# A change to a kernel

A Trainium2 kernel in raw Bass. Each change is traced through the code before it is run; then its result is given, and at the end why.

## The inputs

From the reference program:

~~~python
kernel_name = 'mk_gnn_resnorm_d2_gnn_r8_30dd6c'
~~~

The reference program's inputs, by name, type and shape:

~~~text
x: float32 [6250, 128]
src: int32 [106250]
dst: int32 [106250]
edge_attr_3: float32 [106250, 3]
edge_type_4: int32 [106250]
edge_weight: float32 [106250]
L0_gnn_W_up0: float32 [32, 32]
L0_gnn_W_up1: float32 [32, 32]
L0_gnn_mlp_w0: float32 [8, 64]
L0_gnn_mlp_b0: float32 [64]
L0_gnn_mlp_w1: float32 [64, 64]
L0_gnn_mlp_b1: float32 [64]
L0_gnn_mlp_w2: float32 [64, 128]
L0_gnn_mlp_b2: float32 [128]
L0_gnn_W_out0: float32 [64, 32]
L0_gnn_W_out1: float32 [64, 32]
L1_gnn_W1: float32 [4, 256, 128]
L1_gnn_b1: float32 [4, 128]
L1_gnn_W2: float32 [4, 128, 128]
L1_gnn_b2: float32 [4, 128]
L1_gnn_attn_w: float32 [4, 256]
L1_gnn_attn_b: float32 [4]
L1_gnn_w_ih: float32 [384, 128]
L1_gnn_w_hh: float32 [384, 128]
L1_gnn_b_ih: float32 [384]
L1_gnn_b_hh: float32 [384]
L1_gnn_ln_gamma: float32 [128]
L1_gnn_ln_beta: float32 [128]
~~~

## The kernel

This version passes the check below. Parts that the changes do not touch are left out, as marked.

~~~python
import concourse.bass as bass
from concourse import mybir
from concourse.alu_op_type import AluOpType as ALU
from contextlib import ExitStack
P = 128
N = 6250
E = 106250
H = 128
MUL = 32
NB = 8
T = 4
WIN = 32
TPS = 8
PPS = TPS // 2
SLOTS = 4
STEPS = -(-E // (P * TPS))
TILES = STEPS * TPS
LTILES = TILES + 2 * TPS
NT = -(-N // P)
NP = NT * P
NACC = NP + 16
NACC0 = NP + P
GRP = 7
NG = NT // GRP
PW = H + 1
HID = 64
ECH = 16
SPC = STEPS // (ECH // 2)
# ... lines 29 to 34 stand in the diff
f32, bf16 = mybir.dt.float32, mybir.dt.bfloat16
i32, u32 = mybir.dt.int32, mybir.dt.uint32
ACT = mybir.ActivationFunctionType
AX = mybir.AxisListType
def spread(ap, at, n):
    ap = ap.unsqueeze(at)
    shape = list(ap.shape)
    shape[at] = n
    return ap.to_broadcast(shape)
class Own:
    def __init__(self, eng, sem):
        self.eng, self.sem, self.n = eng, sem, 0
    def did(self, ins):
        self.n += 1
        ins.then_inc(self.sem, 1)
        return self.n
    def then(self, ins):
        self.eng.wait_ge(self.sem, self.did(ins))
class Mem:
    def __init__(self, nc, ctx):
        self.nc, self.ctx = nc, ctx
    def sb(self, name, shape, dt=f32):
        return self.ctx.enter_context(self.nc.sbuf_tensor(name, shape, dt))
    def ps(self, name, shape, dt=f32):
        return self.ctx.enter_context(self.nc.psum_tensor(name, shape, dt))
    def sem(self, name):
        return self.ctx.enter_context(self.nc.semaphore(name))
    def sems(self, name, n):
        return [self.sem(f"{name}{k}") for k in range(n)]
def build(nc, a, out):
    top = ExitStack()
    with top:
        m = Mem(nc, top)
        k = dict(
            acc=m.sb("acc", [P, T * NACC]),
            ident=m.sb("ident", [P, P]),
            iota=m.sb("iota", [P, P]),
            key=m.sb("key", [P, LTILES]),
            dloc=m.sb("dloc", [P, LTILES]),
            typef=m.sb("typef", [P, LTILES]),
            left=m.sb("left", [P, LTILES]),
            start=m.sb("start", [1, LTILES // 2], i32),
            n_left=m.sb("n_left", [1, 2], i32),
            zero=m.sb("zero", [P, 512]),
# ... lines 79 to 84 stand in the diff
            q_idx=nc.dram_tensor("q_idx_d", [P, LTILES], u32).ap(),
            key_row=nc.dram_tensor("key_row_d", [STEPS + 2, TPS * P], bf16).ap(),
            x1=nc.dram_tensor("x1_d", [NP, H], f32).ap(),
            x1_t=nc.dram_tensor("x1_t_d", [P, NP], f32).ap(),
            p_tab=nc.dram_tensor("p_tab_d", [NP * T, PW], f32).ap(),
            q_tab=nc.dram_tensor("q_tab_d", [NACC * T, PW], f32).ap(),
        )
# ... lines 92 to 102 left out
        leftover1(nc, k, dram, later, out)
def layer0_weights(nc, m):
    return dict(
        w0=m.sb("w0", [2 * NB, P]), b0=m.sb("b0", [P, 1]),
        w1=m.sb("w1", [P, P]), b1=m.sb("b1", [P, 1]),
        w2=m.sb("w2", [P, 2 * P]),
        b2=m.sb("b2", [3, 4 * P], bf16), ones=m.sb("ones", [3, P], bf16),
# ... lines 110 to 115 stand in the diff
        out_a=m.sb("out_a", [P, MUL]), out_b=m.sb("out_b", [P, MUL]), att=m.sb("att", [P, 2, T]),
        att_b=m.sb("att_b", [P, T]), w_p=m.sb("w_p", [P, T, PW]), w_q=m.sb("w_q", [P, T, PW]),
        bias_q=m.sb("bias_q", [P, T, PW]),
    )
def update_weights(nc, m):
    return dict(
        w2=m.sb("w2_1", [P, T, H]), b2=m.sb("b2_1", [P, H]), w_ih=m.sb("w_ih", [P, 3 * H]),
# ... lines 123 to 125 left out
def load_later(e, a, w, sem):
    pairs = []
    for c in range(3):
        rows = slice(MUL * c, MUL * (c + 1))
        pairs += [(w["out_a"][rows, :], a["W_out1"][MUL:2 * MUL, :]), (w["out_b"][rows, :], a["W_out1"][0:MUL, :])]
    pairs += [(w["out_a"][3 * MUL:P, :], a["W_out0"][0:MUL, :]), (w["out_b"][3 * MUL:P, :], a["W_out0"][MUL:2 * MUL, :])]
    for part, tab in enumerate((w["w_p"], w["w_q"])):
        rows = slice(H * part, H * (part + 1))
# ... lines 134 to 141 left out
    for to, source in pairs:
        e.dma_start(to, source).then_inc(sem, 16)
    return len(pairs)
def split3(e, own, src, hi, mid, lo, rest):
    own.then(e.tensor_copy(hi, src))
    own.then(e.tensor_tensor(rest, src, hi, ALU.subtract))
    own.then(e.tensor_copy(mid, rest))
    own.then(e.tensor_tensor(rest, rest, mid, ALU.subtract))
    own.then(e.tensor_copy(lo, rest))
def prepare(nc, a, k, dram, w):
    with ExitStack() as ctx:
        m = Mem(nc, ctx)
        acc = k["acc"]
# ... lines 155 to 169 stand in the diff
        over_i, over_r = m.sb("over_i", [P, 1], i32), m.sb("over_r", [P, 1])
        p_idx, q_idx = src_i[:].bitcast(u32), dst_i[:].bitcast(u32)
# ... lines 172 to 216 stand in the diff
                    e.dma_start(w["w0"][NB * half:NB * (half + 1), lo:hi], a["mlp_w0"]).then_inc(ld_w, 16)
                    e.dma_start(w["w1"][lo:hi, lo:hi], a["mlp_w1"]).then_inc(ld_w, 16)
# ... lines 219 to 343 stand in the diff
                own.then(e.tensor_tensor(dst_r.rearrange(by_pair, q=PPS), dst_r.bitcast(i32).rearrange(by_pair, q=PPS),
# ... lines 345 to 409 stand in the diff
    return [e.alloc_register(f"{tag}_start{p}") for p in range(PPS)]
# ... lines 411 to 429 stand in the diff
    return e.matmul(ps_h[:], w["w0"][:], emb, start=True, stop=True)
def layer0_mlp3(e, w, h2, ps_w):
    for bank in range(2):
        e.matmul(ps_w[:, 4 * bank:4 * bank + 4, :], w["ones"][:], w["b2"][:], start=True, stop=False)
    for t in range(PPS):
        last = e.matmul(ps_w[:, 2 * t:2 * t + 2, :], h2[:, t * P:(t + 1) * P], w["w2"][:], start=False,
                        stop=t % 2 == 1)
    return last
class Messages:
# ... lines 439 to 442 left out
        self.cols = [self.msg[:, b, :].rearrange("p (t i m) -> p t i m", t=TPS, m=MUL) for b in range(2)]
# ... lines 444 to 455 left out
    def by_component(self, e, tile, y):
        for c in range(3):
            last = e.activation(self.cols[1][:, tile, c, :], self.ws[:, tile, :], ACT.Copy, scale=y[:, c:c + 1])
        return last
    def tile(self, t, b):
        return self.msg[:, b, t * H:(t + 1) * H]
# ... lines 462 to 477 stand in the diff
        later_ld, iota_ok = m.sem("later_ld"), m.sem("iota_ok")
        IOTA = 3
        src_v = a["src"].bitcast(u32)
        with nc.Block() as block:
            @block.sync
            def _(e):
                def load_idx(j, u):
                    e.dma_start(idx[:, u, :], src_v[:, bass.ds(j * TPS, TPS)]).then_inc(idx_in[u], 16)
                def load_emb(j, h):
# ... lines 487 to 494 stand in the diff
                with e.Fori(0, STEPS // SLOTS - 1) as i:
                    for u in range(SLOTS):
                        load_emb(i * SLOTS + u, u % 2)
                        e.wait_ge(landed[u], i * (16 * TPS) + 16 * TPS)
                        load_idx(i * SLOTS + (u + SLOTS), u)
                for j in range(STEPS - SLOTS, STEPS + 1):
                    load_emb(j, j % 2)
                e.wait_ge(later_ld, 16 * n_later)
                for h in range(2):
# ... lines 504 to 510 stand in the diff
                    e.wait_ge(mm, value)
                    e.activation(out[:], ps[:], ACT.Silu, bias=bias[:]).then_inc(ok, 1)
                def components(j, h, tiles):
                    for t in tiles:
                        last = msgs[h].by_component(e, t, w["y"][:, bass.ds(j * TPS + t, 1), :]
                                                    .rearrange("p t c -> p (t c)"))
# ... lines 517 to 529 left out
            def _(e):
                def first(h, emb_value):
                    e.wait_ge(emb_in[h], emb_value)
                    layer0_mlp1(e, w, emb[:, h, :], ps_h1).then_inc(h1_mm, 1)
# ... lines 534 to 550 left out
                e.sem_inc(acc_own, 2)
                e.sem_inc(plain_ok, 1)
# ... lines 553 to 565 left out
            def _(e):
                acc = k["acc"][:, 0:2 * NACC0].rearrange("p (b n) -> p b n", b=2)
# ... lines 568 to 571 left out
                def add(j, h):
                    e.load([reg], w["start"][0:1, bass.ds(j * PPS, 1)])
                    at = acc[:, :, bass.ds(e.snap(reg, min_val=0, max_val=N), P)]
                    e.wait_ge(sum_mm, j + 1)
                    e.wait_ge(acc_own, j + 2)
                    e.tensor_tensor(at, at, ps_a[:, h, 0:2, :], ALU.add).then_inc(acc_own, 1)
                def messages(i, u, before):
# ... lines 579 to 581 left out
                    e.wait_ge(landed[u], i * (16 * TPS) + 16 * TPS)
# ... lines 583 to 590 left out
                    e.sem_inc(used, 1)
# ... lines 592 to 598 left out
                e.sem_inc(used, SLOTS)
                e.tensor_copy(ps_a[:, :, IOTA, :], spread(k["iota"][:, 0:P], 1, 2)).then_inc(iota_ok, 1)
# ... lines 601 to 608 left out
                e.wait_ge(acc_own, STEPS + 2)
class Turns:
    def __init__(self, turn, gate):
        self.turn, self.gate = turn, gate
    def length(self, plan):
        return sum(x[0] * self.length(x[1]) if isinstance(x[0], int) else 1 for x in plan)
    def emit(self, e, name, plan, done=0, index=()):
        for x in plan:
# ... lines 617 to 622 left out
            else:
                who, work = x
                if who == name:
                    e.wait_ge(self.turn, done + 1)
                    e.sem_inc(self.gate, 1)
                    work(e, index).then_inc(self.turn, 1)
                done = done + 1
def run_if_left(nc, k, m, layer, plan):
    turns = Turns(m.sem("turn"), m.sem("turn_gate"))
    with nc.Block() as block:
        def part(name):
            def run(e):
                flag = e.alloc_register(f"left{layer}_{name}")
                e.load([flag], k["n_left"][0:1, layer:layer + 1])
                with e.If_ne(flag, 0):
                    if name == "sync":
                        e.sem_inc(turns.turn, 1)
# ... lines 640 to 644 left out
def arrived(e, sem, value, turn_nop):
    e.wait_ge(sem, value)
    e.sem_inc(turn_nop, 1)
    return e.nop()
def gather_all(e, idx, table, buf, sem):
    for t in range(TPS):
        e.indirect_dma_start(out=buf[:, t, :], out_offset=None, in_=table,
                             in_offset=bass.IndirectOffsetOnAxis(ap=idx[:, t:t + 1], axis=0)).then_inc(sem, 16)
def leftover0(nc, a, k, dram, w):
    with ExitStack() as ctx:
        m = Mem(nc, ctx)
        idx, emb = m.sb("idx_l", [P, TPS], u32), m.sb("emb_l", [2 * NB, HALF])
        gx, msgs = m.sb("gx_l", [P, TPS, H]), Messages(m, "_l")
# ... lines 658 to 662 left out
        acc = k["acc"][:, 0:2 * NACC0].rearrange("p (b n) -> p b n", b=2)
        wt, x = tiles_of(ps_w[:]), tiles_of(gx[:])
        def load(e, index):
            j, = index
            e.dma_start(emb[:], dram["emb"][bass.ds(j, 1)].rearrange("s r n -> (s r) n")).then_inc(in_l, 16)
            e.dma_start(idx[:], src_v[:, bass.ds(j * TPS, TPS)]).then_inc(in_l, 16)
            return arrived(e, in_l, j * 32 + 32, nop)
# ... lines 670 to 684 left out
            return e.tensor_tensor(hot[:], spread(k["iota"][:, 0:P], 1, TPS), spread(at_node[:], 2, P),
                                   ALU.is_equal)
# ... lines 687 to 691 left out
        def add(e, index):
            at = acc[:, :, bass.ds(index[1] * P, P)]
# ... lines 694 to 707 left out
def leftover1(nc, k, dram, w, out):
    with ExitStack() as ctx:
        m = Mem(nc, ctx)
        idx, idx_q = m.sb("idx_r", [P, TPS], u32), m.sb("idx_rq", [P, TPS], u32)
# ... lines 712 to 718 left out
        acc = k["acc"][:].rearrange("p (t n) -> p t n", t=T)
        x_t, agg, gate_r, gate_z, cand, diff, x_row, row = (m.sb(n + "_r", [P, P]) for n in (
            "x_t", "agg", "gate_r", "gate_z", "cand", "diff", "x_row", "row"))
        b_rz, stats, mv, rstd = (m.sb(n + "_r", [P, c]) for n, c in (("b_rz", 2), ("stats", 6), ("mv", 2), ("rstd", 1)))
        def load(e, index):
            j, = index
            cols = bass.ds(j * TPS, TPS)
            e.dma_start(idx[:], dram["p_idx"][:, cols]).then_inc(in_r, 16)
            e.dma_start(idx_q[:], dram["q_idx"][:, cols]).then_inc(in_r, 16)
            return arrived(e, in_r, j * 32 + 32, nop)
# ... lines 729 to 732 left out
        def add_rows(e, index):
            cols = bass.ds(index[0] * TPS, TPS)
            e.tensor_copy(at_node[:], k["left"][:, cols])
            for to in (sc_t, of_type):
                e.tensor_tensor(to[:], spread(k["iota"][:, 0:T], 1, TPS), spread(k["typef"][:, cols], 2, T),
                                ALU.is_equal)
# ... lines 739 to 744 left out
            return e.tensor_tensor(hot_n[:], spread(k["iota"][:, 0:P], 1, TPS), spread(at_node[:], 2, P),
                                   ALU.is_equal)
# ... lines 747 to 755 left out
        def add(e, index):
            at = acc[:, :, bass.ds(index[1] * P, P)]
# ... lines 758 to 787 left out
        def store(e, index):
            e.dma_start(out[bass.ds(index[0] * P, P), :], row[:]).then_inc(out_r, 16)
            return arrived(e, out_r, index[0] * 16 + 16, nop)
# ... lines 791 to 831 left out
        x_in, x1 = m.sb("x_in1", [P, GRP, H]), m.sb("x1", [P, GRP, H])
        x1_t = m.sb("x1_t", [P, GRP * P])
        sums = m.sb("sums", [P, 2, GRP * P])
        zero = m.sb("zero_b", [P, GRP * P])
        p_buf, q_buf = m.sb("p_buf", [P, GRP, T * PW]), m.sb("q_buf", [P, GRP, T * PW])
        stats, mv, rstd = m.sb("stats", [P, GRP, 6]), m.sb("mv", [P, GRP, 2]), m.sb("rstd", [P, GRP])
        ps_o, ps_t = m.ps("ps_o", [P, 8, P]), m.ps("ps_t1", [P, 8, P])
        ps_p, ps_q = m.ps("ps_p", [P, 2, 512]), m.ps("ps_q", [P, 2, 512])
        w_clear, w_ok, x_ld, x_used, o_mm, sum_ok, var_ok, root_ok, x1_ok, gate = (
            m.sem(n + "_b") for n in ("w_clear", "w_ok", "x_ld", "x_used", "o_mm",
                                      "sum_ok", "var_ok", "root_ok", "x1_ok", "gate"))
# ... lines 843 to 847 left out
        x_g = a["x"].rearrange("(t p) f -> p t f", p=P)
# ... lines 849 to 888 left out
                def load(g):
                    e.wait_ge(x_used, g + 1)
                    e.sem_inc(gate, 1)
                    e.dma_start(x_in[:], x_g[:, bass.ds(g * GRP, GRP), :]).then_inc(x_ld, 16)
# ... lines 893 to 1039 left out
        last = e.tensor_scalar(out[:, t, :], x[:, t, :], mv[:, t, 0:1], rstd[:, t:t + 1],
                               ALU.subtract, ALU.mult)
    return last
def edges1(nc, k, dram, later, out):
    with ExitStack() as ctx:
# ... lines 1045 to 1048 left out
        idx = m.sb("idx1", [P, SLOTS, TPS], u32)
# ... lines 1050 to 1062 left out
        iota, part = ps_row[:, 2 * PPS * WIN:2 * PPS * WIN + P], ps_row[:, 3 * P:3 * P + 1]
        idx_in, landed = m.sems("idx_in1", SLOTS), m.sems("landed1", SLOTS)
        win_in, row_in = m.sems("win_in", 2), m.sems("row_in", 2)
        (used, gate, hot_ok, hx_ok, e_mm, pre_ok, score_ok, hid_ok, sc_ok, sum_mm, acc_own, score_own, zero_ok) = (
            m.sem(n + "_1") for n in ("used", "gate", "hot_ok", "hx_ok", "e_mm", "pre_ok", "score_ok", "hid_ok",
                                      "sc_ok", "sum_mm", "acc_own", "score_own", "zero_ok"))
        w2, b2, w_ih, w_hh, b_ih, b_hh, gamma, beta = (later[n] for n in (
            "w2", "b2", "w_ih", "w_hh", "b_ih", "b_hh", "gamma", "beta"))
        b_rz = m.sb("b_rz1", [P, 2])
        x_t, agg, gate_r, gate_z, cand, diff = (m.sb(n + "_v", [P, UN]) for n in (
            "x_t", "agg", "gate_r", "gate_z", "cand", "diff"))
# ... lines 1074 to 1081 left out
        acc = k["acc"][:].rearrange("p (t n) -> p t n", t=T)
# ... lines 1083 to 1088 left out
        with nc.Block() as block:
# ... lines 1090 to 1095 left out
            def load_idx(e, j, u):
                e.dma_start(idx[:, u, :], dram["p_idx"][:, bass.ds(j * TPS, TPS)]).then_inc(idx_in[u], 16)
# ... lines 1098 to 1114 left out
                def store(g, n):
                    e.wait_ge(y_ok, g + 1)
                    e.dma_start(out_g[:, bass.ds(g * (UN // P), n // P), :], mid[:, 0:n // P, :]).then_inc(y_st, 16)
# ... lines 1118 to 1147 left out
            def _(e):
                regs = start_registers(e, "window_a")
                def rows(j, h):
                    for q, mine in enumerate(groups):
# ... lines 1152 to 1154 left out
                        for t in range(mine.start, mine.stop):
                            last = e.activation(hid[:, h, t, 0:H], hid[:, h, t, 0:H], ACT.Relu,
                                                scale=score[:, h, t:t + 1])
# ... lines 1158 to 1209 left out
            def _(e):
                def receivers(h, q):
                    mine = groups[q]
                    for t in range(mine.start, mine.stop):
                        at = (t - mine.start) * PW
# ... lines 1215 to 1292 left out
            def _(e):
# ... lines 1294 to 1299 left out
                                    spread(k["dloc"][:, tiles], 2, WIN), ALU.is_equal)
                    e.tensor_tensor(hot_t[:, h], spread(iota[:, 0:T], 1, TPS),
                                    spread(k["typef"][:, tiles], 2, T), ALU.is_equal)
# ... lines 1303 to 1305 left out
                def adds(j, h):
                    starts = run_starts(e, k, j, regs)
                    e.wait_ge(sum_mm, j + 1)
                    for p in range(PPS):
                        at = acc[:, :, bass.ds(starts[p], WIN)]
# ... lines 1311 to 1317 left out
                def edge_rows(i, u, before):
# ... lines 1319 to 1329 left out
                    e.sem_inc(used, 1)
# ... lines 1331 to 1339 left out
                def moments(g, n, at):
# ... lines 1341 to 1343 left out
                    e.wait_ge(own_n, g * OWN_N + (at + 1))
                    e.sem_inc(gate_v, 1)
# ... lines 1346 to 1348 left out
                    e.wait_ge(own_n, g * OWN_N + (at + 2))
                    e.tensor_scalar(rstd[:], mv[:, :, 1], LN_EPS, None, ALU.add).then_inc(var_ok, 1)
                def normalise(g, n, c, by_pool):
                    e.wait_ge(root_ok, g * 2 + (c + 1))
                    if not by_pool:
                        e.reciprocal(rstd[:], rstd[:]).then_inc(rec_ok, 1)
# ... lines 1355 to 1359 left out
                def candidate(g, n):
                    e.wait_ge(rz_ok, g * 2 + 2)
                    e.wait_ge(hi_mm, g + 1)
                    e.scalar_tensor_tensor(cand[:, 0:n], ps_u[:, 0, 0:n], b_hh[:, 2:3], gate_r[:, 0:n], ALU.add,
                                           ALU.mult).then_inc(own_f, 1)
                    e.wait_ge(own_f, g * OWN_F + 1)
                    e.tensor_tensor(cand[:, 0:n], cand[:, 0:n], ps_u[:, 0, UN:UN + n], ALU.add).then_inc(cand_ok, 1)
                def blend(g, n):
                    e.wait_ge(tanh_ok, g + 1)
                    e.wait_ge(xt_ld, g * 16 + 16)
                    e.tensor_tensor(diff[:, 0:n], x_t[:, 0:n], cand[:, 0:n], ALU.subtract).then_inc(own_f, 1)
                    e.tensor_tensor(cand[:, 0:n], cand[:, 0:n], x_t[:, 0:n], ALU.add).then_inc(xt_used, 1)
                    e.wait_ge(own_f, g * OWN_F + 2)
                    e.tensor_tensor(diff[:, 0:n], diff[:, 0:n], gate_z[:, 0:n], ALU.mult).then_inc(own_f, 1)
# ... lines 1374 to 1383 left out
                def residual(g, n, by_pool=False):
                    rows = mid[:, 0:n // P, :]
                    normalise(g, n, 0, by_pool).then_inc(own_n, 1)
                    e.wait_ge(own_n, g * OWN_N + 3)
                    e.tensor_tensor(rows, rows, spread(gamma[:], 1, n // P), ALU.mult).then_inc(own_n, 1)
                    e.wait_ge(xr_ld, g * 16 + 16)
                    e.wait_ge(own_n, g * OWN_N + 4)
                    e.tensor_tensor(rows, rows, x_row[:, 0:n // P, :], ALU.add).then_inc(xr_used, 1)
                    e.wait_ge(xr_used, g + 2)
                    e.tensor_tensor(rows, rows, spread(beta[:], 1, n // P), ALU.add).then_inc(res_ok, 1)
# ... lines 1394 to 1410 left out
                e.sem_inc(used, SLOTS)
                e.tensor_copy(iota, k["iota"][:, 0:P]).then_inc(iota_ok, 1)
                e.tensor_copy(part, k["part"][:]).then_inc(iota_ok, 1)
# ... lines 1414 to 1421 left out
                for s in (acc_own, score_own):
                    e.sem_inc(s, 1)
# ... lines 1424 to 1430 left out
                for s in (acc_own, score_own):
                    e.wait_ge(s, STEPS * PPS + 1)
# ... lines 1433 to 1458 left out
def lay_out(np, inputs):
    def flat(v, fill, n):
        v = np.asarray(v)
        pad = np.full((n - v.shape[0],) + v.shape[1:], fill, v.dtype)
        return np.concatenate([v, pad])
    def by_partition(v, tiles):
        v = v.reshape(tiles, P, *v.shape[1:]).swapaxes(0, 1)
        return np.ascontiguousarray(v)
    dst = flat(inputs["dst"], N, LTILES * P)
    length = flat(inputs["edge_weight"], 0.0, TILES * P).reshape(ECH // 2, SPC, PPS, 2, P)
# ... lines 1469 to 1474 stand in the diff
        "start": dst[::2 * P].reshape(1, LTILES // 2),
        "dst_row": dst[:(STEPS + 2) * TPS * P].reshape(STEPS + 2, TPS * P),
        "type_row": flat(inputs["edge_type_4"], 0, LTILES * P)[:(STEPS + 2) * TPS * P].reshape(STEPS + 2, TPS * P),
        "vec": by_partition(flat(inputs["edge_attr_3"], 0.0, TILES * P), TILES),
        "length": length.transpose(0, 3, 1, 2, 4).reshape(ECH, SPC * HALF),
        "mlp_b0": inputs[L0 + "mlp_b0"].reshape(HID, 1),
# ... lines 1481 to 1496 left out
~~~

## The check

Each version is built for the chip and then run in the instruction-level simulator with its race detector on. The run must end, and the outputs must be finite and agree with the reference within bounds. A version can fail by a data race, a semaphore race, a deadlock, NaN or inf, wrong values, a read of memory that it has not written, or a refusal by the build. The simulator fills memory that was never written with NaN and refuses most reads of bytes that still belong to an earlier tile. The race detector takes semaphore waits and drains, with what follows from them, as order. Queue order serves between TensorE's matmuls and transposes, except in the row-tile case below; on another engine it does not order a compute instruction's write after an earlier compute instruction's read, whatever the distance. It also counts as data races, when nothing orders them, two engines on one PSUM bank and 32-partition quadrant, reads included; two matmuls from different row tiles of one tiling mode into one bank and quadrant; and two Pool instructions in which different Q7 cores both read or both write the same 16 partitions, the cores being counted from each operand's start partition. A wait on an engine's compute instruction covers its earlier compute instructions. Most reads of SBUF or PSUM bytes last written under another tensor's name are refused, padding included.

## Change 1, to the kernel above

~~~diff
--- before.py
+++ after.py
@@ -29,6 +29,7 @@
 HALF = P * TPS // 2
 LN_EPS = 1e-5
 FAR = 1.0e6
+OUT_OF_RANGE = 1024.0
 UN = 2 * P
 UNITS = 23
 LAST = UN * UNITS
@@ -79,6 +80,7 @@
             part=m.sb("part", [P, 1]),
         )
         dram = dict(
+            length=nc.dram_tensor("length_d", [ECH, SPC * HALF], f32).ap(),
             emb=nc.dram_tensor("emb_d", [STEPS + 3, 2 * NB, HALF], f32).ap(),
             node0=nc.dram_tensor("node0_d", [NP, H], f32).ap(),
             p_idx=nc.dram_tensor("p_idx_d", [P, LTILES], u32).ap(),
@@ -110,6 +112,8 @@
         y=m.sb("y", [P, TILES, 3]),
         dloc=m.sb("dloc0", [P, LTILES]), left=m.sb("left0", [P, LTILES]),
         start=m.sb("start0", [1, LTILES // 2], i32),
+        idx=m.sb("idx0", [P, SLOTS, TPS], u32), gx=m.sb("gx0", [P, SLOTS, TPS, H]),
+        idx_in=m.sems("idx_in", SLOTS), landed=m.sems("landed", SLOTS),
     )
 def between_weights(nc, m):
     return dict(
@@ -155,15 +159,12 @@
         cols = SPC * HALF
         at = 2 * NACC0
         emb = acc[:, at:at + cols]
-        mask = m.sb("mask", [P, cols], bf16)
         vec = acc[:, at + cols:at + cols + 3 * TILES].rearrange("p (t c) -> p t c", c=3)
         vec2 = acc[:, at + cols + 3 * TILES:at + cols + 6 * TILES].rearrange("p (t c) -> p t c", c=3)
-        EARLY = 3
         spans = [slice(lo * HALF, hi * HALF) for lo, hi in ((0, SPC // 2), (SPC // 2, SPC))]
         src_i, dst_i, type_i = (m.sb(n, [P, LTILES], i32) for n in ("src_i", "dst_i", "type_i"))
         start_i = m.sb("start_i", [P, LTILES // 2], i32)
-        dstf, srcf = (m.sb(n, [P, LTILES]) for n in ("dstf", "srcf"))
-        hit = srcf
+        dstf, hit = (m.sb(n, [P, LTILES]) for n in ("dstf", "hit"))
         startf = m.sb("startf", [P, LTILES // 2])
         over = m.sb("over", [P, LTILES // 2 + 2 * PPS])
         past = over[:, PPS:PPS + LTILES // 2]
@@ -172,45 +173,47 @@
         n_hit, one = m.sb("n_hit", [P, 2]), m.sb("one", [P, 1])
         norm2 = m.sb("norm2", [P, TILES])
         rows, row = STEPS + 2, TPS * P
+        keys = 2 * row + PPS + row // 2
+        scratch = keys + 2 * TILES
+        length, beyond = (acc[:, keys + n * TILES:keys + (n + 1) * TILES] for n in range(2))
         dst_r, type_r = (acc[0:rows, n * row:(n + 1) * row] for n in range(2))
         start_r = acc[0:rows, 2 * row:2 * row + PPS]
-        key_r = acc[0:rows, 2 * row + PPS:2 * row + PPS + row // 2].bitcast(bf16)
+        key_r = acc[0:rows, 2 * row + PPS:keys].bitcast(bf16)
         ld_row, row_ok, row_st = m.sem("ld_row"), m.sem("row_ok"), m.sem("row_st")
         centre_i, centre = m.sb("centre_i", [P, 1], i32), m.sb("centre", [P, 1])
-        b2f = m.sb("b2f", [3, P])
-        b2_hi, b2_mid, b2_lo = (m.sb(n, [3, P], bf16) for n in ("b2_hi", "b2_mid", "b2_lo"))
+        b2f, b2_of = m.sb("b2f", [3, 4, P]), m.sb("b2_of", [3, 3])
+        b2_parts = [m.sb(n, [3, 4 * P], bf16) for n in ("b2_hi", "b2_mid", "b2_lo")]
         w_up = m.sb("w_up", [P, P])
-        x_in = m.sb("x_in", [P, 2, GRP, H])
-        x_t = m.sb("x_t", [P, GRP * P])
-        tab = m.sb("tab", [P, GRP, H])
-        ps_t = m.ps("ps_t", [P, 8, P])
-        ps_m = m.ps("ps_m", [P, 8, P])
+        XT = GRP * P
+        x_t = [w["gx"][:, u].rearrange("p t f -> p (t f)")[:, 0:XT] for u in range(SLOTS)]
+        tab = m.sb("tab", [P, 2, GRP, H])
+        ps_m = m.ps("ps_m", [P, 2, 8, P])
         ps_n = m.ps("ps_n", [1, 2])
-        ld_edge, ld_len, ld_vec, ld_w, ld_up, ld_b2 = (m.sem(n) for n in (
-            "ld_edge", "ld_len", "ld_vec", "ld_w", "ld_up", "ld_b2"))
-        ld_x = m.sems("ld_x", 2)
+        ld_len, ld_dst, ld_type, ld_src, ld_start, ld_wide, ld_vec, ld_w, ld_up, ld_b2 = (m.sem(n) for n in (
+            "ld_len", "ld_dst", "ld_type", "ld_src", "ld_start", "ld_wide", "ld_vec", "ld_w", "ld_up", "ld_b2"))
+        ld_x = m.sems("ld_x", SLOTS)
         clear_ok, up_clear, w_clear, gate = (m.sem(n) for n in ("clear_ok", "up_clear", "w_clear", "gate"))
         v_own, s_own, g_own = (m.sem(n) for n in ("v_own", "s_own", "g_own"))
-        clip_ok, exp_ok, emb_ok, norm_ok, root_ok, hits_ok, count_ok, idx_ok, split_ok = (m.sem(n) for n in (
-            "clip_ok", "exp_ok", "emb_ok", "norm_ok", "root_ok", "hits_ok", "count_ok", "idx_ok", "split_ok"))
-        emb_st, stored, tr_ok, xt_ok, mm_ok, tab_ok, tab_st = (m.sem(n) for n in (
-            "emb_st", "stored", "tr_ok", "xt_ok", "mm_ok", "tab_ok", "tab_st"))
+        len_ok, len_st, exp_ok, norm_ok, root_ok, hits_ok, count_ok, idx_ok = (m.sem(n) for n in (
+            "len_ok", "len_st", "exp_ok", "norm_ok", "root_ok", "hits_ok", "count_ok", "idx_ok"))
+        emb_st, stored, mm_ok, tab_ok, tab_st = (m.sem(n) for n in ("emb_st", "stored", "mm_ok", "tab_ok", "tab_st"))
         with nc.Block() as block:
             @block.sync
             def _(e):
+                e.dma_start(length, a["length"].rearrange("r (a c) -> (r a) c", c=TILES)).then_inc(ld_len, 16)
+                e.dma_start(dst_i[:], a["dst"]).then_inc(ld_dst, 16)
+                e.dma_start(start_i[:], a["start"].to_broadcast([P, LTILES // 2])).then_inc(ld_start, 16)
+                e.dma_start(w["start"][:], a["start"]).then_inc(ld_start, 16)
+                for u in range(SLOTS):
+                    e.dma_start(w["idx"][:, u, :], a["src"].bitcast(u32)[:, u * TPS:(u + 1) * TPS])\
+                        .then_inc(w["idx_in"][u], 16)
+                e.wait_ge(len_ok, 1)
+                e.dma_start(dram["length"].rearrange("r (a c) -> (r a) c", c=TILES), length).then_inc(len_st, 16)
+                e.dma_start(vec, a["vec"]).then_inc(ld_vec, 16)
+                e.wait_ge(len_st, 16)
                 for q in range(ECH):
                     e.dma_start(emb[NB * q:NB * q + NB, :],
-                                a["length"][q:q + 1, :].to_broadcast([NB, cols])).then_inc(ld_len, 16)
-                e.dma_start(dst_i[:], a["dst"]).then_inc(ld_edge, 16)
-                e.dma_start(start_i[:], a["start"].to_broadcast([P, LTILES // 2])).then_inc(ld_edge, 16)
-                e.dma_start(type_i[:], a["type"]).then_inc(ld_edge, 16)
-                e.dma_start(src_i[:], a["src"]).then_inc(ld_edge, 16)
-                e.dma_start(w["start"][:], a["start"]).then_inc(ld_edge, 16)
-                e.dma_start(vec, a["vec"]).then_inc(ld_vec, 16)
-                e.dma_start(dst_r.bitcast(i32), a["dst_row"]).then_inc(ld_row, 16)
-                e.dma_start(type_r.bitcast(i32), a["type_row"]).then_inc(ld_row, 16)
-                e.dma_start(start_r.bitcast(i32), a["start"].rearrange("o (j q) -> (o j) q", q=PPS))\
-                    .then_inc(ld_row, 16)
+                                dram["length"][q:q + 1, :].to_broadcast([NB, cols])).then_inc(ld_wide, 16)
                 e.wait_ge(w_clear, 3)
                 for half in range(2):
                     lo, hi = HID * half, HID * (half + 1)
@@ -219,125 +222,146 @@
                     e.dma_start(w["w2"][lo:hi, P * half:P * (half + 1)], a["mlp_w2"]).then_inc(ld_w, 16)
                     e.dma_start(w["b0"][lo:hi, :], a["mlp_b0"]).then_inc(ld_w, 16)
                     e.dma_start(w["b1"][lo:hi, :], a["mlp_b1"]).then_inc(ld_w, 16)
-                e.dma_start(b2f[:], a["mlp_b2"].to_broadcast([3, P])).then_inc(ld_b2, 16)
+                for tile in range(4):
+                    e.dma_start(b2f[:, tile, :], a["mlp_b2"].to_broadcast([3, P])).then_inc(ld_b2, 16)
+                e.dma_start(type_i[:], a["type"]).then_inc(ld_type, 16)
+                e.dma_start(src_i[:], a["src"]).then_inc(ld_src, 16)
+                e.dma_start(dst_r.bitcast(i32), a["dst_row"]).then_inc(ld_row, 16)
+                e.dma_start(type_r.bitcast(i32), a["type_row"]).then_inc(ld_row, 16)
+                e.dma_start(start_r.bitcast(i32), a["start"].rearrange("o (j q) -> (o j) q", q=PPS))\
+                    .then_inc(ld_row, 16)
+                e.wait_ge(clear_ok, 1)
+                for s in range(3):
+                    e.dma_start(dram["emb"][STEPS + s], k["zero"][0:2 * NB, :]).then_inc(stored, 16)
                 for n, span in enumerate(spans):
-                    e.wait_ge(emb_ok, n + 1)
+                    e.wait_ge(exp_ok, n + 1)
                     first, steps = span.start // HALF, (span.stop - span.start) // HALF
                     for g in range(ECH // 2):
                         at_step = SPC * g + first
                         e.dma_start(dram["emb"][at_step:at_step + steps].rearrange("s r n -> r s n"),
                                     emb[2 * NB * g:2 * NB * (g + 1), span].rearrange("r (s n) -> r s n", s=steps))\
                             .then_inc(emb_st, 16)
-                e.wait_ge(clear_ok, 1)
-                for s in range(3):
-                    e.dma_start(dram["emb"][STEPS + s], k["zero"][0:2 * NB, :]).then_inc(stored, 16)
                 e.wait_ge(row_ok, 1)
                 e.dma_start(dram["key_row"], key_r).then_inc(row_st, 16)
-                e.wait_ge(idx_ok, 2)
+                e.wait_ge(idx_ok, 1)
                 e.dma_start(dram["p_idx"], p_idx).then_inc(stored, 16)
                 e.dma_start(dram["q_idx"], q_idx).then_inc(stored, 16)
-                e.wait_ge(split_ok, 1)
-                for r, part in enumerate((b2_hi, b2_mid, b2_lo)):
-                    for tile in range(4):
-                        e.dma_start(w["b2"][r:r + 1, P * tile:P * (tile + 1)], part[r:r + 1, :])\
-                            .then_inc(stored, 16)
-                e.wait_ge(stored, 16 * (3 + 2 + 12))
+                e.wait_ge(stored, 16 * (3 + 2))
                 e.wait_ge(emb_st, 16 * ECH)
                 e.wait_ge(ld_w, 16 * 10)
             @block.scalar
             def _(e):
+                def load(g):
+                    e.dma_start(x_t[g % SLOTS], a["x_t"][:, g * XT:(g + 1) * XT]).then_inc(ld_x[g % SLOTS], 16)
+                load(0)
                 e.wait_ge(up_clear, 1)
                 e.dma_start(w_up[0:MUL, 0:MUL], a["W_up0"]).then_inc(ld_up, 16)
                 for c in range(3):
                     e.dma_start(w_up[MUL + c:MUL + c + 3 * (MUL - 1) + 1:3, MUL * (c + 1):MUL * (c + 2)],
                                 a["W_up1"]).then_inc(ld_up, 16)
-                def node_table(g):
-                    e.wait_ge(tr_ok, g + 1)
-                    e.activation(x_t[:].rearrange("p (t n) -> p t n", t=GRP), ps_t[:, 0:GRP, :], ACT.Copy)\
-                        .then_inc(xt_ok, 1)
+                for g in range(1, SLOTS):
+                    load(g)
+                for g in range(NG):
                     e.wait_ge(mm_ok, g + 1)
-                    if not isinstance(g, int):
-                        e.wait_ge(tab_st, g * 16)
-                    e.activation(tab[:], ps_m[:, 0:GRP, :], ACT.Copy, scale=float(MUL) ** -0.5)\
+                    if g + SLOTS < NG:
+                        load(g + SLOTS)
+                    if g >= 2:
+                        e.wait_ge(tab_st, 16 * (g - 1))
+                    e.activation(tab[:, g % 2], ps_m[:, g % 2, 0:GRP, :], ACT.Copy, scale=float(MUL) ** -0.5)\
                         .then_inc(tab_ok, 1)
-                node_table(0)
-                with e.Fori(1, EARLY) as g:
-                    node_table(g)
-                e.wait_ge(g_own, 3)
+                e.wait_ge(norm_ok, 1)
+                e.activation(norm2[:], norm2[:], ACT.Sqrt).then_inc(root_ok, 1)
+                e.wait_ge(ld_wide, 16 * ECH)
                 for n, span in enumerate(spans):
-                    e.wait_ge(clip_ok, n + 1)
                     e.activation(emb[:, span], emb[:, span], ACT.Square, bias=centre[:], scale=float(NB - 1))\
                         .then_inc(s_own, 1)
+                for n, span in enumerate(spans):
                     e.wait_ge(s_own, n + 1)
                     e.activation(emb[:, span], emb[:, span], ACT.Exp, scale=-0.5).then_inc(exp_ok, 1)
-                e.wait_ge(norm_ok, 1)
-                e.activation(norm2[:], norm2[:], ACT.Sqrt).then_inc(root_ok, 1)
-                with e.Fori(EARLY, NG) as g:
-                    node_table(g)
             @block.gpsimd
             def _(e):
                 own = Own(e, g_own)
                 e.memset(w_up[:], 0.0).then_inc(up_clear, 1)
-                own.then(e.memset(k["ident"][:], 0.0))
-                own.then(e.affine_select(out=k["ident"][:], in_=k["ident"][:], compare_op=ALU.not_equal,
-                                         fill=1.0, base=0, pattern=[[-1, P]], channel_multiplier=1))
                 own.then(e.iota(centre_i[:], pattern=[[0, 1]], base=0, channel_multiplier=1))
                 own.then(e.iota(over_i[:], pattern=[[0, 1]], base=1, channel_multiplier=1))
                 own.then(e.iota(over[:], pattern=[[UN, LTILES // (2 * SLOTS * PPS) + 1], [0, SLOTS * PPS]],
                                 base=-2 * UN, channel_multiplier=0, allow_small_or_imprecise_dtypes=True))
-                e.iota(k["part"][:], pattern=[[0, 1]], base=0, channel_multiplier=1,
-                       allow_small_or_imprecise_dtypes=True)
-                e.iota(k["iota"][:], pattern=[[1, P]], base=0, channel_multiplier=0,
-                       allow_small_or_imprecise_dtypes=True)
+                own.then(e.iota(k["part"][:], pattern=[[0, 1]], base=0, channel_multiplier=1,
+                                allow_small_or_imprecise_dtypes=True))
+                own.then(e.iota(k["iota"][:], pattern=[[1, P]], base=0, channel_multiplier=0,
+                                allow_small_or_imprecise_dtypes=True))
                 e.memset(w["w0"][:], 0.0).then_inc(w_clear, 1)
                 e.memset(w["w1"][:], 0.0).then_inc(w_clear, 1)
                 e.memset(w["w2"][:], 0.0).then_inc(w_clear, 1)
                 e.memset(w["b2_1"][:], 0.0)
                 e.memset(k["zero"][:], 0.0).then_inc(clear_ok, 1)
-                x_g = a["x"].rearrange("(t p) f -> p t f", p=P)
-                node0_g = dram["node0"].rearrange("(t p) f -> p t f", p=P)
-                def load(g, h):
-                    e.dma_start(x_in[:, h], x_g[:, bass.ds(g * GRP, GRP), :]).then_inc(ld_x[h], 16)
-                def load_again(g, h):
-                    e.wait_ge(tr_ok, g - 1)
-                    e.sem_inc(gate, 1)
-                    load(g, h)
-                def store(g):
+                own.then(e.memset(k["ident"][:], 0.0))
+                own.then(e.affine_select(out=k["ident"][:], in_=k["ident"][:], compare_op=ALU.not_equal,
+                                         fill=1.0, base=0, pattern=[[-1, P]], channel_multiplier=1))
+                node0_g = dram["node0"].rearrange("(p t) f -> p t f", p=P)
+                for g in range(NG):
                     e.wait_ge(tab_ok, g + 1)
                     e.sem_inc(gate, 1)
-                    e.dma_start(node0_g[:, bass.ds(g * GRP, GRP), :], tab[:]).then_inc(tab_st, 16)
-                for g in range(2):
-                    load(g, g)
-                with e.Fori(0, (NG - 3) // 2) as i:
-                    for h in range(2):
-                        load_again(i * 2 + (h + 2), h)
-                        store(i * 2 + h)
-                load_again(NG - 1, 0)
-                for g in range(NG - 3, NG):
-                    store(g)
+                    e.dma_start(node0_g[:, g * GRP:(g + 1) * GRP, :], tab[:, g % 2]).then_inc(tab_st, 16)
                 e.wait_ge(tab_st, 16 * NG)
+                e.sem_inc(gate, 1)
+                for u in range(SLOTS):
+                    e.wait_ge(w["idx_in"][u], 16)
+                    e.sem_inc(gate, 1)
+                    gather_step(e, w["idx"], dram["node0"], w["gx"], w["landed"], u)
             @block.vector
             def _(e):
                 own = Own(e, v_own)
-                e.wait_ge(g_own, 3)
+                e.memset(acc[:, scratch:at], 0.0)
+                e.wait_ge(ld_len, 16)
+                own.then(e.tensor_scalar(beyond, length, 1.0, OUT_OF_RANGE, ALU.is_gt, ALU.mult))
+                e.scalar_tensor_tensor(length, length, 0.0, beyond, ALU.max, ALU.add).then_inc(len_ok, 1)
+                e.wait_ge(g_own, 5)
                 own.then(e.tensor_scalar(centre_i[:], centre_i[:], NB - 1, None, ALU.bitwise_and))
                 own.then(e.tensor_scalar(centre[:], centre_i[:], -1.0, None, ALU.mult))
-                e.wait_ge(g_own, 5)
                 own.then(e.tensor_scalar(over_i[:], over_i[:], P - SLOTS, None, ALU.bitwise_and))
                 own.then(e.tensor_scalar(over_r[:], over_i[:], float(UN // SLOTS), -2.0 * UN, ALU.mult, ALU.add))
                 own.then(e.tensor_scalar(over_r[:], over_r[:], float(LAST), None, ALU.min))
-                e.wait_ge(ld_len, 16 * ECH)
-                for span in spans:
-                    own.then(e.tensor_scalar(mask[:, span], emb[:, span], 1.0, None, ALU.is_le))
-                    e.tensor_scalar(emb[:, span], emb[:, span], 0.0, 1.0, ALU.max, ALU.min).then_inc(clip_ok, 1)
+                own.did(e.memset(one[:], 1.0))
+                e.memset(w["ones"][:], 1.0)
+                e.wait_ge(ld_dst, 16)
+                e.wait_ge(ld_start, 16 * 2)
+                own.did(e.tensor_copy(dstf[:], dst_i[:]))
+                own.then(e.tensor_copy(startf[:], start_i[:]))
+                pairs = "p (g t) -> p g t"
+                of_step = startf[:].rearrange("p (j q) -> p j q", q=PPS)[:, :, 0]
+                own.then(e.tensor_tensor(w["dloc"][:].rearrange(pairs, t=TPS), dstf[:].rearrange(pairs, t=TPS),
+                                         spread(of_step, 2, TPS), ALU.subtract))
+                own.then(e.scalar_tensor_tensor(startf[:], past, float(LAST), startf[:], ALU.min, ALU.max))
+                own.did(e.scalar_tensor_tensor(k["start"][:], past[0:1, :], float(LAST), w["start"][:],
+                                               ALU.min, ALU.max))
+                own.then(e.tensor_tensor(k["dloc"][:].rearrange(pairs, t=2), dstf[:].rearrange(pairs, t=2),
+                                         spread(startf[:], 2, 2), ALU.subtract))
                 e.wait_ge(ld_vec, 16)
                 own.then(e.tensor_tensor(vec2, vec, vec, ALU.mult))
                 e.tensor_reduce(norm2[:], vec2, AX.X, ALU.add).then_inc(norm_ok, 1)
-                e.wait_ge(ld_edge, 16 * 5)
-                own.did(e.tensor_copy(dstf[:], dst_i[:]))
-                own.did(e.tensor_copy(startf[:], start_i[:]))
-                own.did(e.scalar_tensor_tensor(k["start"][:], past[0:1, :], float(LAST), w["start"][:],
-                                               ALU.min, ALU.max))
+                e.wait_ge(ld_w, 16 * 10)
+                own.did(e.tensor_scalar(w["w0"][:], w["w0"][:], float(NB) ** 0.5, None, ALU.mult))
+                e.wait_ge(ld_b2, 16 * 4)
+                b2_all = b2f[:].rearrange("p t n -> p (t n)")
+                split3(e, own, b2_all, *(part[:] for part in b2_parts), b2_all)
+                for r in range(3):
+                    own.then(e.tensor_scalar(b2_of[:, r:r + 1], k["part"][0:3, :], float(r), None, ALU.is_equal))
+                own.then(e.tensor_scalar(w["b2"][:], b2_parts[0][:], b2_of[:, 0:1], None, ALU.mult))
+                for r in range(1, 3):
+                    own.then(e.scalar_tensor_tensor(w["b2"][:], b2_parts[r][:], b2_of[:, r:r + 1], w["b2"][:],
+                                                    ALU.mult, ALU.add))
+                e.wait_ge(root_ok, 1)
+                own.then(e.tensor_scalar(norm2[:], norm2[:], 1e-12, None, ALU.add))
+                own.then(e.reciprocal(norm2[:], norm2[:]))
+                own.then(e.tensor_scalar(norm2[:], norm2[:], 3.0 ** 0.5, None, ALU.mult))
+                own.did(e.tensor_tensor(w["y"][:], vec, spread(norm2[:], 2, 3), ALU.mult))
+                e.wait_ge(ld_type, 16)
+                own.then(e.tensor_copy(k["typef"][:], type_i[:]))
+                e.wait_ge(ld_src, 16)
+                own.did(e.scalar_tensor_tensor(p_idx, src_i[:], float(T), k["typef"][:], ALU.mult, ALU.add))
+                own.did(e.scalar_tensor_tensor(q_idx, dstf[:], float(T), k["typef"][:], ALU.mult, ALU.add))
+                e.sem_inc(idx_ok, 1)
                 e.wait_ge(ld_row, 16 * 3)
                 own.then(e.tensor_scalar(start_r.bitcast(i32), start_r.bitcast(i32), over_r[0:rows, :], None, ALU.max))
                 by_pair = "p (q n) -> p q n"
@@ -345,65 +369,31 @@
                                          spread(start_r.bitcast(i32), 2, 2 * P), ALU.subtract))
                 e.scalar_tensor_tensor(key_r, dst_r, float(T), type_r.bitcast(i32), ALU.mult, ALU.add)\
                     .then_inc(row_ok, 1)
-                own.did(e.tensor_copy(k["typef"][:], type_i[:]))
-                own.then(e.tensor_copy(srcf[:], src_i[:]))
-                pairs = "p (g t) -> p g t"
-                own.did(e.scalar_tensor_tensor(p_idx, srcf[:], float(T), k["typef"][:], ALU.mult, ALU.add))
-                own.did(e.scalar_tensor_tensor(q_idx, dstf[:], float(T), k["typef"][:], ALU.mult, ALU.add))
-                of_step = startf[:].rearrange("p (j q) -> p j q", q=PPS)[:, :, 0]
-                own.then(e.tensor_tensor(w["dloc"][:].rearrange(pairs, t=TPS), dstf[:].rearrange(pairs, t=TPS),
-                                         spread(of_step, 2, TPS), ALU.subtract))
-                own.then(e.scalar_tensor_tensor(startf[:], past, float(LAST), startf[:], ALU.min, ALU.max))
-                own.then(e.tensor_tensor(k["dloc"][:].rearrange(pairs, t=2), dstf[:].rearrange(pairs, t=2),
-                                        spread(startf[:], 2, 2), ALU.subtract))
-                e.sem_inc(idx_ok, 2)
-                for n, span in enumerate(spans):
-                    e.wait_ge(exp_ok, n + 1)
-                    e.scalar_tensor_tensor(emb[:, span], emb[:, span], float(NB) ** 0.5, mask[:, span],
-                                           ALU.mult, ALU.mult).then_inc(emb_ok, 1)
                 own.did(e.scalar_tensor_tensor(k["key"][:], k["typef"][:], float(WIN), k["dloc"][:],
                                                ALU.mult, ALU.add))
-                own.did(e.memset(one[:], 1.0))
-                e.memset(w["ones"][:], 1.0)
                 for layer, (dloc, left, width) in enumerate(((w["dloc"], w["left"], P), (k["dloc"], k["left"], WIN))):
                     own.then(e.tensor_scalar(hit[:], dloc[:], 0.0, None, ALU.is_ge))
                     own.then(e.scalar_tensor_tensor(hit[:], dloc[:], float(width), hit[:], ALU.is_lt, ALU.mult))
                     own.did(e.scalar_tensor_tensor(left[:], hit[:], -FAR, dstf[:], ALU.mult, ALU.add))
                     own.then(e.tensor_reduce(n_hit[:, layer:layer + 1], hit[:, 0:TILES], AX.X, ALU.add))
+                e.sem_inc(hits_ok, 1)
                 own.then(e.scalar_tensor_tensor(k["key"][:], k["key"][:], 1.0, hit[:], ALU.add, ALU.mult))
                 own.did(e.tensor_scalar(k["key"][:], k["key"][:], 1.0, None, ALU.subtract))
-                e.sem_inc(hits_ok, 1)
-                e.wait_ge(root_ok, 1)
-                own.then(e.tensor_scalar(norm2[:], norm2[:], 1e-12, None, ALU.add))
-                own.then(e.reciprocal(norm2[:], norm2[:]))
-                own.then(e.tensor_scalar(norm2[:], norm2[:], 3.0 ** 0.5, None, ALU.mult))
-                own.did(e.tensor_tensor(w["y"][:], vec, spread(norm2[:], 2, 3), ALU.mult))
-                e.wait_ge(ld_b2, 16)
-                split3(e, own, b2f[:], b2_hi[:], b2_mid[:], b2_lo[:], b2f[:])
-                e.sem_inc(split_ok, 1)
                 e.wait_ge(row_st, 16)
-                e.memset(acc[:, 0:2 * NACC0], 0.0)
+                e.memset(acc[:, 0:scratch], 0.0)
                 e.wait_ge(count_ok, 1)
                 e.tensor_scalar(k["n_left"][:], ps_n[:], -1.0, float(P * TILES), ALU.mult, ALU.add)
             @block.tensor
             def _(e):
-                e.wait_ge(g_own, 2)
                 e.wait_ge(ld_up, 16 * 4)
-                def node_table(g, h, loaded):
-                    e.wait_ge(ld_x[h], loaded)
+                for g in range(NG):
+                    e.wait_ge(ld_x[g % SLOTS], 16 * (g // SLOTS + 1))
+                    if g >= 2:
+                        e.wait_ge(tab_ok, g - 1)
                     for t in range(GRP):
-                        last = e.transpose(ps_t[:, t, :], x_in[:, h, t, :], k["ident"][:])
-                    last.then_inc(tr_ok, 1)
-                    e.wait_ge(xt_ok, g + 1)
-                    if not isinstance(g, int) or g:
-                        e.wait_ge(tab_ok, g)
-                    for t in range(GRP):
-                        last = e.matmul(ps_m[:, t, :], x_t[:, t * P:(t + 1) * P], w_up[:], start=True, stop=True)
+                        last = e.matmul(ps_m[:, g % 2, t, :], x_t[g % SLOTS][:, t * P:(t + 1) * P], w_up[:],
+                                        start=True, stop=True)
                     last.then_inc(mm_ok, 1)
-                node_table(0, 0, 16)
-                with e.Fori(0, (NG - 1) // 2) as i:
-                    node_table(i * 2 + 1, 1, i * 16 + 16)
-                    node_table(i * 2 + 2, 0, i * 16 + 32)
                 e.wait_ge(hits_ok, 1)
                 e.matmul(ps_n[:], one[:], n_hit[:], start=True, stop=True).then_inc(count_ok, 1)
 def start_registers(e, tag):
@@ -411,19 +401,21 @@
 def run_starts(e, k, j, regs):
     e.load(regs, k["start"][0:1, bass.ds(j * PPS, PPS)])
     return [e.snap(r, min_val=0, max_val=N) for r in regs]
-def gather_loop(e, idx, idx_in, table, buf, landed, used, gate):
+def gather_step(e, idx, table, buf, landed, h):
+    for t in range(TPS):
+        e.indirect_dma_start(
+            out=buf[:, h, t, :], out_offset=None, in_=table,
+            in_offset=bass.IndirectOffsetOnAxis(ap=idx[:, h, t:t + 1], axis=0),
+        ).then_inc(landed[h], 16)
+def gather_loop(e, idx, idx_in, table, buf, landed, used, gate, first=0):
     slots = len(landed)
-    with e.Fori(0, STEPS // slots) as i:
+    with e.Fori(first, STEPS // slots) as i:
         for h in range(slots):
             e.wait_ge(idx_in[h], i * 16 + 16)
             e.sem_inc(gate, 1)
             e.wait_ge(used, i * slots + (h + 1))
             e.sem_inc(gate, 1)
-            for t in range(TPS):
-                e.indirect_dma_start(
-                    out=buf[:, h, t, :], out_offset=None, in_=table,
-                    in_offset=bass.IndirectOffsetOnAxis(ap=idx[:, h, t:t + 1], axis=0),
-                ).then_inc(landed[h], 16)
+            gather_step(e, idx, table, buf, landed, h)
 def tiles_of(x):
     return x.rearrange("p t (i m) -> p t i m", m=MUL)
 def layer0_mlp1(e, w, emb, ps_h):
@@ -462,16 +454,15 @@
 def edges0(nc, a, k, dram, w, later):
     with ExitStack() as ctx:
         m = Mem(nc, ctx)
-        idx = m.sb("idx0", [P, SLOTS, TPS], u32)
+        idx, gx, idx_in, landed = (w[n] for n in ("idx", "gx", "idx_in", "landed"))
         emb = m.sb("emb0", [2 * NB, 2, HALF])
-        gx = m.sb("gx0", [P, SLOTS, TPS, H])
         h1, h2 = m.sb("h1", [P, HALF]), m.sb("h2", [P, HALF])
         msgs = [Messages(m, str(h)) for h in range(2)]
         hot = m.sb("hot0", [P, 2, TPS, P])
         ps_h1, ps_h2 = m.ps("ps_h1", [P, HALF]), m.ps("ps_h2", [P, HALF])
         ps_w = m.ps("ps_w", [P, 2, TPS, H])
         ps_a = m.ps("ps_a", [P, 2, 4, P])
-        idx_in, emb_in, landed = m.sems("idx_in", SLOTS), m.sems("emb_in", 2), m.sems("landed", SLOTS)
+        emb_in = m.sems("emb_in", 2)
         used, gate, h1_mm, h1_ok, h2_mm, h2_ok, w_mm, half_ok, plain_ok, ws_ok, y_ok, own, sum_mm, acc_own = (
             m.sem(n) for n in ("used", "gate0", "h1_mm", "h1_ok", "h2_mm", "h2_ok", "w_mm", "half_ok", "plain_ok",
                                "ws_ok", "y_ok", "own0", "sum_mm", "acc_own"))
@@ -487,8 +478,6 @@
                     e.wait_ge(h1_mm, j + 1)
                     e.dma_start(emb[:, h, :], dram["emb"][bass.ds(j + 2, 1)].rearrange("s r n -> (s r) n"))\
                         .then_inc(emb_in[h], 16)
-                for u in range(SLOTS):
-                    load_idx(u, u)
                 for h in range(2):
                     e.dma_start(emb[:, h, :], dram["emb"][h]).then_inc(emb_in[h], 16)
                 n_later = load_later(e, a, later, later_ld)
@@ -504,7 +493,7 @@
                     e.wait_ge(emb_in[h], 16 * (STEPS // 2 + 2 - h))
             @block.gpsimd
             def _(e):
-                gather_loop(e, idx, idx_in, dram["node0"], gx, landed, used, gate)
+                gather_loop(e, idx, idx_in, dram["node0"], gx, landed, used, gate, first=1)
             @block.scalar
             def _(e):
                 def silu(out, ps, bias, mm, ok, value):
@@ -1469,6 +1458,7 @@
     L0, L1 = "L0_gnn_", "L1_gnn_"
     arrays = {
         "x": flat(inputs["x"], 0.0, NP),
+        "x_t": flat(inputs["x"], 0.0, NP).reshape(P, NT, H).transpose(2, 1, 0).reshape(H, NP),
         "src": by_partition(flat(inputs["src"], 0, LTILES * P), LTILES),
         "dst": by_partition(dst, LTILES),
         "type": by_partition(flat(inputs["edge_type_4"], 0, LTILES * P), LTILES),
~~~

### Trace

1. Inventory, in diff order.
- Constants: `OUT_OF_RANGE`. DRAM: `length_d`.
- `layer0_weights` gains `idx0`, `gx0`, `idx_in`, `landed`.
- `prepare`: `mask`, `srcf`, `x_in`, `ps_t` go. `length` and `beyond` lie in `acc`, `x_t` lies in `gx`, `tab` and `ps_m` have two halves, and the b2 parts are wide.
- Sync: new load order, length round trip through DRAM, `idx_ok` now 1.
- Scalar: x loads on four semaphores, unrolled node loop, Square and Exp after it.
- Pool: `ident` later, stores in a `(p t)` layout, step-0 to step-3 gathers.
- Vector: reordered, b2 assembled by masks, `w0` scaled, `acc` cleared in two parts.
- Tensor: no transposes.
- `gather_step`, `gather_loop(first=1)`, `edges0` taking buffers from `w`, host `x_t`.

2. Geometry. STEPS=104, TILES=832, LTILES=848, NT=49, NP=6272, NACC0=6400, NG=7, cols=6656. `keys`=2048+4+512=2564 and `scratch`=4228. `length` is 2564:3396, `beyond` is 3396:4228, `at`=12800, and the upper region ends at 24448 of 25152. 16x6656 viewed with c=832 is 128x832. Nothing overlaps.

3. Do the length values stay right? Above 1 they become d+1024. Square gives about 5e7, and Exp of minus half of that is 0, which replaces the mask. The factor sqrt(8) moves to `w["w0"]` after `e.wait_ge(ld_w, 16 * 10)`. The length store waits `len_ok`, and the broadcast reads wait `len_st` 16. Values close.

4. Can a clear hit bytes that are still read? `e.memset(acc[:, scratch:at], 0.0)` touches 4228:12800, which nobody else uses. `acc[:, 0:scratch]` is cleared after `row_st` 16. Sync issued that DMA after its own `len_st` wait, so the length read is over too. Closed.

5. Pool's `g_own` counts: centre_i 1, over_i 2, over 3, part 4, iota 5, ident 6 and 7. Vector waits 5, which covers every Pool value it reads, `part` included. Scalar reads `centre` after `norm_ok`, raised by a Vector instruction behind the waited write of `centre`. Closed.

6. Is `idx_ok` early? The lines are `own.did(... p_idx ...)`, `own.did(... q_idx ...)`, `e.sem_inc(idx_ok, 1)`, with no wait between. The Trainium skill's PSUM page says that a sequencer's increment is no completion signal for engine work in flight. Sync, however, runs `e.wait_ge(row_ok, 1)` before `e.wait_ge(idx_ok, 1)`. `row_ok` rides on the `key_r` instruction, issued after two later `own.then` waits whose counts cover both index writes. The DMA reads are therefore ordered by `row_ok`.

7. Indices: `p_idx` overwrites `src_i` element for element and stays below 2^24. `dst_i` was copied to `dstf` and that copy waited on before `q_idx` overwrites it. `hit` is now its own tensor, written before it is read.

8. b2: `b2_of[:, r]` is 1 only on row r, so row r of `w["b2"]` receives part r plus exact zeros. `ld_b2` totals 64. Each step uses `then`. Closed.

9. Layout: host column t*128+p is node p*49+t. Matmul output partition p, tile t goes to `node0_g[p, t]`, which under `(p t)` is the same node.

10. x slots. Loads 0..3 go first. For g=0,1,2, load g+4 follows `mm_ok` g+1. `ld_x[0]` is waited at 16 by g=0 and at 32 by g=4, and load 4 is issued only after matmul 0 passed its wait. Each slot therefore has one load in flight.

11. PSUM: each half of `ps_m` is 4096 bytes, two banks. Matmul g=2 waits `tab_ok` 1 before reusing half 0; g=6 waits 5. Scalar reads the other half's banks meanwhile. Closed.

12. `tab` slots, by hand. Scalar g=0 writes `tab[:,0]` and raises `tab_ok` to 1; Pool issues store 0 with `.then_inc(tab_st, 16)`. Scalar g=1 has no `tab_st` wait, writes `tab[:,1]` and raises `tab_ok` to 2. Pool passes `e.wait_ge(tab_ok, 2)` and issues store 1 on the same `tab_st`. Scalar g=2 then executes `e.wait_ge(tab_st, 16)` before rewriting `tab[:,0]`, which store 0 reads.

13. Does anything finish store 0 before store 1 is issued? Pool's loop holds only the `tab_ok` wait, `e.sem_inc(gate, 1)` and the DMA. Its only `tab_st` wait is after the loop, at 112. Scalar's first is at g=2, and `tab_ok` 2 does not depend on it. Both stores can be in flight. The Trainium skill's DMA page says that each of the 16 SDMA engines posts its own +1, that two DMAs in flight on one semaphore can fill each other's count, and that one semaphore per in-flight slot is needed.

14. Middle and last trips. At g=4 the wait is 48. Store 2 was issued after `tab_ok` 3 and store 3 after `tab_ok` 4, so the 48 can mix increments of stores 2 and 3. At g=6 the wait is 80, with stores 4 and 5 possibly open. Issue on one Pool queue does not settle which store's increments make up these counts. The replaced code had one `tab` and waited `g*16` with g stores issued, the full count. The new partial count can be met by different increments, and Scalar may overwrite `tab[:,0]` while store 0 reads it.

15. Gathers: Pool waits `tab_st` 112 and each `idx_in[u]` 16, then writes `gx`. All matmuls reading `gx` are finished through `tab_ok` 7. In `edges0`, `first=1` gives `idx_in` 32 and `used` 5, which agree with the reload and the initial `SLOTS`. `landed` persists through `w`.

16. Space in `prepare`: additions 16384+128+3584+1536+2304+12 against removals 13312+7168+3584, a net of about -116 bytes. No cycle of waits shows: length, vec, norm and node tables advance independently.

17. Weighing: the index store closes through `row_ok`. The riskiest remaining place is the partial wait on `tab_st` with two stores open. A semaphore race there is the expected first failure; the overwrite of `tab` is its data side.

Verdict before the run: it fails with a semaphore race (chance of passing: 21 in 100).

### Result

The version failed with a semaphore race.

~~~text
SemaphoreRace: Activation (I-150) waits for semaphore $144 tab_st >= 16, which can be met by Pool (I-198) (incremented it to 16) and also by Pool (I-201) (incremented it to 32): on hardware the wait may pass after either.
~~~

## Trying a fix

Steps 13 and 14 found this fault: Activation I-150 is Scalar's g=2 wait for `tab_st` >= 16, and Pool I-198 and I-201 are likely stores 0 and 1. Each half of `tab` needs its own completion count.

~~~diff
--- before.py
+++ after.py
@@ -197,5 +197,6 @@
         len_ok, len_st, exp_ok, norm_ok, root_ok, hits_ok, count_ok, idx_ok = (m.sem(n) for n in (
             "len_ok", "len_st", "exp_ok", "norm_ok", "root_ok", "hits_ok", "count_ok", "idx_ok"))
-        emb_st, stored, mm_ok, tab_ok, tab_st = (m.sem(n) for n in ("emb_st", "stored", "mm_ok", "tab_ok", "tab_st"))
+        emb_st, stored, mm_ok, tab_ok = (m.sem(n) for n in ("emb_st", "stored", "mm_ok", "tab_ok"))
+        tab_st = m.sems("tab_st", 2)
         with nc.Block() as block:
             @block.sync
@@ -267,5 +268,5 @@
                         load(g + SLOTS)
                     if g >= 2:
-                        e.wait_ge(tab_st, 16 * (g - 1))
+                        e.wait_ge(tab_st[g % 2], 16 * (g // 2))
                     e.activation(tab[:, g % 2], ps_m[:, g % 2, 0:GRP, :], ACT.Copy, scale=float(MUL) ** -0.5)\
                         .then_inc(tab_ok, 1)
@@ -303,6 +304,8 @@
                     e.wait_ge(tab_ok, g + 1)
                     e.sem_inc(gate, 1)
-                    e.dma_start(node0_g[:, g * GRP:(g + 1) * GRP, :], tab[:, g % 2]).then_inc(tab_st, 16)
-                e.wait_ge(tab_st, 16 * NG)
+                    e.dma_start(node0_g[:, g * GRP:(g + 1) * GRP, :], tab[:, g % 2]).then_inc(tab_st[g % 2], 16)
+                e.wait_ge(tab_st[0], 16 * ((NG + 1) // 2))
+                e.sem_inc(gate, 1)
+                e.wait_ge(tab_st[1], 16 * (NG // 2))
                 e.sem_inc(gate, 1)
                 for u in range(SLOTS):
~~~

Store g+2 needs `tab_ok` g+3, which Scalar raises only after its wait on that half, so each semaphore has one store open. The totals are four stores, 64, and three, 48; Pool waits for both before gathering. One more semaphore is taken. A second fault in the reordered `prepare` or the early gathers, hidden until now, is the main risk. Chance of passing: 80 in 100.

The patched version passed the check.

The run confirms that one count per half of `tab` removes the race and that no other fault shows under the check; the patched version was not run on a chip. The patch cures the fault. It gives up no overlap: two stores may still be open, one per half, and each wait names only the store that read its half. The price is one more semaphore.

## Why change 1 failed

The rule that decides the case is in the message, and the Trainium skill's DMA page supports it: a wait for part of a joint count does not name the DMA that finished, unless the uncounted DMA is ordered after the wait or after the counted ones. Store 1 was ordered after neither. Before the change, the wait in `node_table` asked for all that had been issued.

By that page a chip is exposed too: Scalar could overwrite `tab[:, 0]` while store 0 still reads it and corrupt `node0`.

The trace in hindsight. Steps 12 and 13 decided it, by finding stores 0 and 1 both open. Step 14's later cases recount correctly: the waits for 48 and 80 can be met with increments of store 3 or store 5 while store 2 or store 4 is still open. The space sum in step 16 also holds: 23948 bytes added per partition, 24064 removed, net -116.

Step 5 is too broad in saying that the wait for 5 covers every Pool value that Vector reads. Vector also reads the zeros that Pool's `e.memset(w["w0"][:], 0.0)` left, and that line comes after count 5; the order there runs through `w_clear` and `ld_w`. Step 16 is right that no cycle shows, but not that the parts advance independently: Sync issues the `vec` load behind its `len_ok` wait, and Scalar runs Sqrt, Square and Exp only after its node loop.

The `idx_ok` doubt in step 6 was closed from the code through `row_ok`. The patched version keeps those lines, and the check accepts them.

To carry over. When DMAs share a semaphore, as when one staging buffer becomes two, count those that can be open at each reuse wait. If the wait asks for less than all that can have been issued on its semaphore, each uncounted DMA must be ordered after the wait or after the counted ones. Otherwise separate the counts, for example with one semaphore per slot, or wait for the full count.
